# A change to a kernel

A Trainium2 kernel in raw Bass. Each change is traced through the code before it is run; then its result is given, and at the end why.

## The inputs

From the reference program:

~~~python
kernel_name = 'mk_gnn_ffn_d1_gnn_r8_e8e657'
~~~

The reference program's inputs, by name, type and shape:

~~~text
x: float32 [1250, 768]
src: int32 [40000]
dst: int32 [40000]
L0_gnn_W1: float32 [768, 1024]
L0_gnn_a_src1: float32 [4, 256]
L0_gnn_a_dst1: float32 [4, 256]
L0_gnn_b1: float32 [1024]
L0_gnn_g1: float32 [1024]
L0_gnn_be1: float32 [1024]
L0_gnn_Wr1: float32 [768, 1024]
L0_gnn_br1: float32 [1024]
L0_gnn_W2: float32 [1024, 768]
L0_gnn_a_src2: float32 [1, 768]
L0_gnn_a_dst2: float32 [1, 768]
L0_gnn_b2: float32 [768]
L0_gnn_g2: float32 [768]
L0_gnn_be2: float32 [768]
L0_gnn_Wr2: float32 [1024, 768]
L0_gnn_br2: float32 [768]
L0_ffn_Wqk: float32 [768, 1536]
L0_ffn_bqk: float32 [1536]
L0_ffn_Wv: float32 [3, 768, 256]
L0_ffn_bv: float32 [3, 256]
L0_ffn_conv_w: float32 [256, 1, 3]
L0_ffn_conv_b: float32 [256]
L0_ffn_glob: float32 [4, 256]
L0_ffn_pos_bias: float32 [64, 64]
L0_ffn_Wg1: float32 [768, 32]
L0_ffn_bg1: float32 [32]
L0_ffn_Wg2: float32 [32, 3]
L0_ffn_bg2: float32 [3]
L0_ffn_Wp: float32 [768, 768]
L0_ffn_bp: float32 [768]
~~~

## The kernel

This version passes the check below. Parts that the changes do not touch are left out, as marked.

~~~python
import concourse.bass as bass
# ... lines 2 to 7 stand in the diff
U16 = mybir.dt.uint16
ALU = mybir.AluOpType
ACT = mybir.ActivationFunctionType
AX = mybir.AxisListType
NODES, C_IN = 1250, 768
P = 128
NB = 10
NPAD = NB * P
KT = C_IN // P
HEADS, HID = 4, 256
HC = HEADS * HID
HKT = HC // P
EDGES, EDGE_P = 40000, 125
CHUNKS = EDGES // EDGE_P
# ... lines 22 to 26 left out
SLOPE = 0.2
ABSENT = -1.0e30
BANK = 512
class Chain:
    def __init__(self, eng, sem, links=0, turn=0):
        self.eng, self.sem, self.links, self.turn, self.n = eng, sem, links, turn, 0
    def __call__(self, instruction):
        instruction.then_inc(self.sem, 1)
        self.n += 1
        self.eng.wait_ge(self.sem, self.turn * self.links + self.n)
    def end(self):
        assert self.n == self.links, self.n
# ... lines 39 to 47 left out
    def sb(name, shape, dt):
        return ctx.enter_context(nc.sbuf_tensor(name, shape, dt))
# ... lines 50 to 55 left out
def blocks_by_two(eng):
    with eng.Fori(0, NB // 2) as turn:
        for u in (0, 1):
            yield turn * 2 + u, u, turn
def x_loads(b, u):
    return (b - u) * 8 + 16
def one_ahead(eng, early, late):
    early(0, 0)
    with eng.Fori(0, NB // 2 - 1) as turn:
        early(turn * 2 + 1, 1)
        late(turn * 2, 0)
        early(turn * 2 + 2, 0)
        late(turn * 2 + 1, 1)
# ... lines 69 to 71 left out
def count_edges(nc, src, dst, counts):
    with ExitStack() as ctx:
        sb, ps, sem = scope(nc, ctx)
# ... lines 75 to 91 left out
        sums_free, order = sem("sums_free"), sem("order0")
# ... lines 93 to 105 left out
        def _(pool):
# ... lines 107 to 118 left out
            pool.partition_all_reduce(span_all[0:EDGE_P, :], span[0:EDGE_P, :], EDGE_P,
                                      bass.bass_isa.ReduceOp.max).then_inc(span_reduced, 1)
        @block.vector
        def _(dve):
            link = Chain(dve, order)
# ... lines 124 to 137 left out
            end, start, groups, total = (row[0:1, i, :] for i in range(4))
# ... lines 139 to 148 left out
            dve.tensor_copy(table[0:1, 2, :], total).then_inc(table_ready, 1)
            dve.wait_ge(table_ready, 1)
            dve.wait_ge(ids_ready, 1)
            with dve.Fori(0, NB) as b:
                first, groups, before = bounds(dve, b)
                with dve.Fori(0, groups) as i:
                    turn = before + i
                    slot = dve.snap((turn % 2) * GROUP)
                    chunk = first_chunk(dve, first, i)
                    dve.wait_ge(slots_free, turn + 1)
# ... lines 159 to 167 left out
        def _(pe):
# ... lines 169 to 171 left out
            for b, u, _ in blocks_by_two(pe):
                first, groups, before = bounds(pe, b)
# ... lines 174 to 179 left out
                with pe.Fori(0, groups) as i:
                    turn = before + i
# ... lines 182 to 191 left out
        def _(act):
            act.sem_inc(sums_free, 2)
            act.wait_ge(table_ready, 1)
            for b, u, _ in blocks_by_two(act):
                first, groups, before = bounds(act, b)
                act.wait_ge(slots_free, before + groups + 2)
                act.activation(counts[:, bass.ds(b, 1), :], sums[u][:, 0:NPAD], ACT.Copy).then_inc(sums_free, 1)
def split_wait(eng, passed):
    eng.sem_inc(passed, 1)
def normalize(nc, dve, pool_sems, link, value, stats, out, width):
    stats_ready, root_ready, passed, count = pool_sems
# ... lines 203 to 206 left out
    split_wait(dve, passed)
    dve.bn_aggr(stats[:, 0:2], stats[:, 8:8 + 6 * n]).then_inc(stats_ready, 1)
    dve.wait_ge(root_ready, count)
    return dve.tensor_scalar(out, value, stats[:, 0:1], stats[:, 3:4], ALU.subtract, ALU.mult)
def root(nc, pool, stats, eps_half, chain):
    chain(pool.tensor_tensor(stats[:, 2:3], stats[:, 1:2], eps_half[:, 0:1], ALU.add))
    return pool.tensor_tensor(stats[:, 3:4], stats[:, 2:3], eps_half[:, 1:2], ALU.pow)
def project(nc, kt, heads, width, normalized, x, residual, w, w_skip, b_skip, a_src, a_dst, ident, ones, eps_half,
            xl, src_row, dst_col, skip):
    F, C = heads * width, kt * P
    PARTS = [(n, min(BANK, F - n)) for n in range(0, F, BANK)]
    with ExitStack() as ctx:
        sb, ps, sem = scope(nc, ctx)
        L = f"_p{heads}"
# ... lines 221 to 228 left out
        stats = [sb(f"stats{L}{u}", [P, 24], FP32) for u in (0, 1)]
# ... lines 230 to 233 left out
        ps_t = ps("ps_t" + L, [P, 2 * BANK])
# ... lines 235 to 237 left out
        (w_in, skip_w_in, rows_in, x_free, stats_ready, root_ready, pool_order, xn_ready, turned, xT_moved,
         product, product_free, skipped, skip_free, terms_done, diag_ready, row_ready, row_free, biased,
         out_ready, order, passed) = (
            sem(n + L) for n in (
# ... lines 242 to 244 left out
        x_in, res_in, skip_out = ([sem(f"{n}{L}{u}") for u in (0, 1)] for n in ("x_in", "res_in", "skip_out"))
        block = ctx.enter_context(nc.Block())
        def rows_of(dram, b):
            return dram[bass.ds(b, 1), :, :].rearrange("b p c -> (b p) c")
        @block.sync
        def _(sp):
            for b, u, _ in blocks_by_two(sp):
                sp.wait_ge(x_free, b + 1)
                sp.dma_start(xt[u][:, :], rows_of(x, b)).then_inc(x_in[u], 16)
                if res:
                    sp.wait_ge(out_ready, b + 1)
                    sp.dma_start(res[u][:, :], rows_of(residual, b)).then_inc(res_in[u], 16)
        @block.gpsimd
        def _(pool):
            pool.dma_start(skip_bias[:, :], b_skip.partition_broadcast(P)).then_inc(rows_in, 16)
            for i, a in enumerate((a_src, a_dst)):
                pool.dma_start(att[:, i, :], a.rearrange("h c -> (h c)").partition_broadcast(P)).then_inc(rows_in, 16)
            if normalized:
                for b, u, _ in blocks_by_two(pool):
                    chain = Chain(pool, pool_order, 1, b)
                    pool.wait_ge(stats_ready, b + 1)
                    root(nc, pool, stats[u], eps_half, chain).then_inc(root_ready, 1)
                    chain.end()
        @block.vector
        def _(dve):
# ... lines 270 to 272 left out
            dve.wait_ge(rows_in, 48)
            def norm(b, u):
                if not normalized:
                    return
                link = Chain(dve, order, 2, b)
                dve.wait_ge(x_in[u], x_loads(b, u))
                dve.wait_ge(turned, b + 1)
# ... lines 280 to 284 left out
            def finish(b, u):
                dve.wait_ge(product, b + 1)
                for h in range(heads):
                    for i in (0, 1):
                        last = dve.tensor_tensor_reduce(
                            out=unused[:, i, h, :], in0=ps_w[:, h * width:(h + 1) * width],
                            in1=att[:, i, h * width:(h + 1) * width], scale=1.0, scalar=0.0, op0=ALU.mult,
                            op1=ALU.add, accum_out=terms[u][:, i * heads + h:i * heads + h + 1])
                last.then_inc(terms_done, 1)
                dve.wait_ge(terms_done, b + 1)
                dve.tensor_copy(dst_col[:, bass.ds(b, 1), :], terms[u][:, heads:2 * heads].unsqueeze(1))
                for h in range(heads):
                    last = dve.tensor_scalar(diag[u][:, h, :], ident[:, :], terms[u][:, h:h + 1], None, ALU.mult)
                last.then_inc(diag_ready, 1)
                dve.wait_ge(skip_out[u], x_loads(b, u))
                dve.wait_ge(skipped, b + 1)
                last = dve.tensor_tensor(out[u][:, :], ps_s[:, 0:F], skip_bias[:, :], ALU.add)
                last.then_inc(skip_free, 1)
                if res:
                    dve.wait_ge(skip_free, b + 2)
                    dve.wait_ge(res_in[u], x_loads(b, u))
                    last = dve.tensor_tensor(out[u][:, :], out[u][:, :], res[u][:, :], ALU.add)
                    last.then_inc(out_ready, 1)
            one_ahead(dve, norm, finish)
        @block.scalar
        def _(act):
# ... lines 311 to 320 left out
            def move_xT(b, u):
                act.wait_ge(turned, b + 3)
                act.activation(xT[u][:, :, :], ps_t[:, 0:C].rearrange("p (k c) -> p k c", k=kt), ACT.Copy).then_inc(xT_moved, 1)
            def keep(b, u):
                act.wait_ge(terms_done, b + 1)
                act.activation(xl[:, bass.ds(b, 1), :], ps_w[:, 0:F].unsqueeze(1), ACT.Copy).then_inc(product_free, 1)
                act.wait_ge(row_ready, b + 1)
                act.activation(src_row[:, :, bass.ds(b * P, P)], ps_a[:, 0:heads * P].rearrange("p (h c) -> p h c", h=heads),
                               ACT.Copy).then_inc(row_free, 1)
# ... lines 330 to 333 left out
                act.dma_start(rows_of(skip, b), out[u][:, :]).then_inc(skip_out[u], 16)
# ... lines 335 to 338 left out
        def _(pe):
            pe.sem_inc(turned, 2)
            def transposes(b, u):
                if normalized:
                    pe.wait_ge(xn_ready, b + 1)
                else:
                    pe.wait_ge(x_in[u], x_loads(b, u))
                pe.wait_ge(xT_moved, b + 1)
                for k in range(kt):
                    last = pe.transpose(ps_t[:, k * P:(k + 1) * P], xn[u][:, k * P:(k + 1) * P], ident[:, :])
                last.then_inc(turned, 1)
                if not normalized:
                    pe.wait_ge(turned, b + 3)
                    pe.sem_inc(x_free, 1)
            def products(b, u):
                pe.wait_ge(xT_moved, b + 2)
                for to, of, free, done in ((ps_w, weights, product_free, product), (ps_s, skips, skip_free, skipped)):
                    pe.wait_ge(free, b + 1)
                    for n, wide in PARTS:
                        for k in range(kt):
                            last = pe.matmul(to[:, n:n + wide], xT[u][:, k, :], of[:, k, n:n + wide],
                                             start=(k == 0), stop=(k == kt - 1))
                    last.then_inc(done, 1)
                pe.wait_ge(diag_ready, b + 1)
                pe.wait_ge(row_free, b + 1)
                pe.matmul(ps_a[:, 0:heads * P], ones[:, :], diag[u][:, :, :].rearrange("p h c -> p (h c)"),
                          start=True, stop=True).then_inc(row_ready, 1)
            if not normalized:
                pe.sem_inc(x_free, 2)
# ... lines 368 to 379 stand in the diff
            for lag, step in steps:
                k = j - lag
                if first <= k < end:
                    step(turn * 2 + k // heads, k % heads, turn * UNITS + k, k % UNITS)
        peeled = -(-longest // UNITS)
        for turn in range(peeled):
            for j in range(UNITS):
                tick(turn, j, first=-turn * UNITS)
        with eng.Fori(peeled, NB // 2) as turn:
            for j in range(UNITS):
# ... lines 390 to 421 stand in the diff
        @block.sync
        def _(sp):
            for i, r in enumerate((bias, gain, shift)):
                sp.dma_start(rows[:, i, :], r.partition_broadcast(P)).then_inc(rows_in, 16)
            for u in (0, 1):
# ... lines 427 to 454 stand in the diff
            def edges(b):
                return counts[:, bass.ds(b, 1), :].rearrange("p b n -> p (b n)")
            def largest(b, head, unit, j):
                u, bu, c = j % 2, j // heads % 2, cols[j % 2]
                if head == 0:
# ... lines 460 to 518 stand in the diff
                bu = j // heads % 2
                dve.wait_ge(shifted_out, b + 1)
                dve.wait_ge(skip_in[bu], x_loads(b, bu))
                if relu:
                    last = dve.scalar_tensor_tensor(out=h[bu][:, :], in0=h[bu][:, :], scalar=0.0, in1=skip_t[bu][:, :],
                                                    op0=ALU.max, op1=ALU.add)
                else:
                    last = dve.tensor_tensor(h[bu][:, :], h[bu][:, :], skip_t[bu][:, :], ALU.add)
# ... lines 527 to 563 stand in the diff
                last.then_inc(turned, 1)
# ... lines 565 to 578 stand in the diff
        sb, ps, sem = scope(nc, ctx)
        xt = [sb(f"xt_n{u}", [P, C_IN], FP32) for u in (0, 1)]
        xn = [sb(f"xn_n{u}", [P, C_IN], FP32) for u in (0, 1)]
        stats = [sb(f"stats_n{u}", [P, 24], FP32) for u in (0, 1)]
        ps_t = [ps(f"ps_t_n{u}", [P, 2 * BANK]) for u in (0, 1)]
        x_free, stats_ready, root_ready, pool_order, xn_ready, turned, moved, order, passed = (
            sem(n + "_n") for n in ("x_free", "stats_ready", "root_ready", "pool_order", "xn_ready",
                                    "turned", "moved", "order", "passed"))
        x_in = [sem(f"x_in_n{u}") for u in (0, 1)]
        block = ctx.enter_context(nc.Block())
        @block.sync
        def _(sp):
            for b, u, _ in blocks_by_two(sp):
                sp.wait_ge(x_free, b + 1)
                sp.dma_start(xt[u][:, :], x[bass.ds(b, 1), :, :].rearrange("b p c -> (b p) c")).then_inc(x_in[u], 16)
        @block.gpsimd
        def _(pool):
            for b, u, _ in blocks_by_two(pool):
                chain = Chain(pool, pool_order, 1, b)
                pool.wait_ge(stats_ready, b + 1)
                root(nc, pool, stats[u], eps_half, chain).then_inc(root_ready, 1)
                chain.end()
        @block.vector
        def _(dve):
            dve.sem_inc(x_free, 2)
            for b, u, _ in blocks_by_two(dve):
                link = Chain(dve, order, 2, b)
                dve.wait_ge(x_in[u], x_loads(b, u))
                dve.wait_ge(turned, b + 1)
                normalize(nc, dve, (stats_ready, root_ready, passed, b + 1), link, xt[u][:, :], stats[u],
                          xn[u][:, :], C_IN).then_inc(xn_ready, 1)
                link.end()
# ... lines 611 to 613 left out
        def _(pe):
            pe.sem_inc(turned, 2)
            for b, u, _ in blocks_by_two(pe):
                pe.wait_ge(xn_ready, b + 1)
                pe.wait_ge(moved, b + 1)
                for k in range(KT):
                    last = pe.transpose(ps_t[u][:, k * P:(k + 1) * P], xn[u][:, k * P:(k + 1) * P], ident[:, :])
                last.then_inc(turned, 1)
        @block.scalar
        def _(act):
            act.sem_inc(moved, 2)
            for b, u, _ in blocks_by_two(act):
                act.wait_ge(turned, b + 3)
                act.activation(xnT[:, :, bass.ds(b * P, P)], ps_t[u][:, 0:C_IN].rearrange("p (k c) -> p k c", k=KT),
                               ACT.Copy).then_inc(moved, 1)
def choose_experts(nc, xnT, w1, b1, w2, b2, share):
    with ExitStack() as ctx:
        sb, ps, sem = scope(nc, ctx)
# ... lines 632 to 635 left out
        hidden = sb("gate_hidden", [GATE, NPAD], FP32)
        gate = sb("gate", [P, NB, EXPERTS], FP32)
        expd = sb("gate_exp", [P, NB, EXPERTS], FP32)
        largest, total = sb("gate_max", [P, NB, 1], FP32), sb("gate_sum", [P, NB, 1], FP32)
        keep = sb("gate_keep", [P, NB, EXPERTS], FP32)
        above = sb("gate_above", [P, 6, NB], FP32)
        ps_h = ps("ps_hidden", [GATE, 3 * BANK])
        ps_g = ps("ps_gate", [P, BANK])
        loaded, hidden_done, hidden_ready, logits_done, shifted, exp_ready, order = (
# ... lines 645 to 654 left out
        def _(pe):
            pe.wait_ge(loaded, 64)
            for n in range(0, NPAD, BANK):
                wide = min(BANK, NPAD - n)
# ... lines 659 to 668 left out
        def _(act):
            act.wait_ge(hidden_done, 1)
            act.activation(hidden[:, :], ps_h[:, 0:NPAD], ACT.Relu, bias=gate_b1[:, :]).then_inc(hidden_ready, 1)
            for i in (0, 1):
                act.wait_ge(shifted, i + 1)
                act.activation(expd[:, :, :], gate[:, :, :], ACT.Exp).then_inc(exp_ready, 1)
        @block.vector
        def _(dve):
            link = Chain(dve, order)
            def of(t):
# ... lines 679 to 684 left out
            dve.tensor_tensor(gate[:, :, :], gate[:, :, :], of(largest), ALU.subtract).then_inc(shifted, 1)
            dve.wait_ge(exp_ready, 1)
# ... lines 687 to 698 left out
            dve.tensor_tensor(gate[:, :, :], gate[:, :, :], of(largest), ALU.subtract).then_inc(shifted, 1)
            dve.wait_ge(exp_ready, 2)
# ... lines 701 to 704 left out
def run_experts(nc, xnT, wqk, bqk, wv, bv, conv_w, conv_b, share, ident, y):
# ... lines 706 to 708 left out
    with ExitStack() as ctx:
        sb, ps, sem = scope(nc, ctx)
# ... lines 711 to 721 left out
        cols = [sb(f"softmax{u}", [P, 4], FP32) for u in (0, 1)]
# ... lines 723 to 732 left out
        def _(sp):
# ... lines 734 to 739 left out
            with sp.Fori(0, EXPERTS) as e:
                sp.wait_ge(values_done, e + 1)
                for g in (0, 1):
                    sp.dma_start(w[:, g, :, :], wqk.rearrange("(k p) (g e c) -> g p k e c", p=P, g=2, e=EXPERTS)
                                 [g, :, :, bass.ds(e, 1), :].rearrange("p k e c -> p k (e c)")).then_inc(w_in, 16)
# ... lines 745 to 760 left out
        def _(pe):
# ... lines 762 to 764 left out
            with pe.Fori(0, EXPERTS) as e:
                pe.wait_ge(w_in, (e + 1) * 48)
                for i in range(2 * CT):
                    g, c = divmod(i, CT)
                    to = (ps_a, ps_b)[i % 2]
# ... lines 770 to 773 left out
                    for n in range(0, NPAD, BANK):
                        wide = min(BANK, NPAD - n)
# ... lines 776 to 787 left out
                def score(i):
                    pe.wait_ge(a_free, e * (NB + CT) + CT + i + 1)
                    for n in range(0, (i + 1) * P, BANK):
                        wide = min(BANK, (i + 1) * P - n)
# ... lines 792 to 795 left out
                def turn(i):
# ... lines 797 to 819 left out
        def _(act):
# ... lines 821 to 824 left out
            with act.Fori(0, EXPERTS) as e:
                for i in range(2 * CT):
                    g, c = divmod(i, CT)
                    of, free = ((ps_a, a_free), (ps_b, b_free))[i % 2]
                    bias = qk_bias[:, g, bass.ds(e, 1), c:c + 1].rearrange("p e c -> p (e c)")
                    act.wait_ge(projected, e * MINE + i + 1)
                    if g == 0:
                        act.activation(raw[:, c, 1:NODES + 1], of[:, 0:NODES], ACT.Identity, bias=bias).then_inc(free, 1)
                        act.wait_ge(free, e * (NB + CT) + 2)
                        act.activation(qT[:, c, 0:NODES], raw[:, c, 0:NODES], ACT.Identity,
                                       scale=taps[:, bass.ds(e, 1), c, 0:1].rearrange("p e t -> p (e t)"),
                                       bias=tap_bias[:, bass.ds(e, 1), c:c + 1].rearrange("p e c -> p (e c)")
                                       ).then_inc(q_tap, 1)
                    else:
                        act.activation(kT[:, c, :], of[:, 0:NPAD], ACT.Identity, bias=bias).then_inc(free, 1)
                for i in range(NB):
                    wide = (i + 1) * P
                    act.wait_ge(max_ready, e * NB + i + 1)
                    act.activation(prob[i % 2][:, 0:wide], ps_a[:, 0:wide], ACT.Exp, scale=SCALE,
                                   bias=cols[i % 2][:, 1:2], accum_out=cols[i % 2][:, 2:3]).then_inc(prob_ready, 1)
                    act.wait_ge(prob_ready, e * NB + i + 1)
                    act.sem_inc(a_free, 1)
                    act.wait_ge(turned, e * NB + i + 1)
                    act.activation(prob_T[i % 2][:, 0:i + 1, :], ps_b[:, 0:wide].rearrange("p (s t) -> p s t", t=P),
                                   ACT.Copy).then_inc(b_free, 1)
        @block.vector
        def _(dve):
            dve.wait_ge(loaded, 64)
            dve.wait_ge(consts, 2)
            with dve.Fori(0, EXPERTS) as e:
# ... lines 855 to 864 left out
                for b in range(NB):
                    dve.wait_ge(projected, e * MINE + 2 * CT + b + 1)
                    dve.tensor_tensor(v[:, b, :], ps_y[b % 2][:, 0:HD],
                                      v_bias[:, bass.ds(e, 1), :].rearrange("p e c -> p (e c)"), ALU.add).then_inc(v_ready, 1)
                    dve.wait_ge(v_ready, e * NB + b + 1)
                    dve.sem_inc(y_free, 1)
                def softmax_max(i):
                    c = cols[i % 2]
                    dve.wait_ge(scored, e * NB + i + 1)
                    dve.tensor_tensor(ps_a[:, i * P:(i + 1) * P], ps_a[:, i * P:(i + 1) * P], future[:, :],
                                      ALU.add).then_inc(masked, 1)
# ... lines 876 to 878 left out
                    dve.tensor_scalar(c[:, 1:2], c[:, 0:1], -SCALE, None, ALU.mult).then_inc(max_ready, 1)
                def take(i):
                    c = cols[i % 2]
                    dve.wait_ge(summed, e * NB + i + 1)
                    dve.reciprocal(c[:, 3:4], c[:, 2:3]).then_inc(order, 1)
                    dve.wait_ge(order, e * 3 * NB + LINKS[i][1])
                    dve.tensor_tensor(c[:, 3:4], c[:, 3:4], share[:, bass.ds(e, 1), i:i + 1].rearrange("p e b -> p (e b)"),
                                      ALU.mult).then_inc(order, 1)
                    dve.wait_ge(order, e * 3 * NB + LINKS[i][1] + 1)
                    dve.tensor_scalar(y[:, i, bass.ds(e * HD, HD)], ps_y[i % 2][:, 0:HD], c[:, 3:4], None,
                                      ALU.mult).then_inc(taken, 1)
                    dve.wait_ge(taken, e * NB + i + 1)
                    dve.sem_inc(y_free, 1)
# ... lines 892 to 897 left out
def project_out(nc, y, w, bias, x, ident, out):
    PARTS = [(n, min(BANK, C_IN - n)) for n in range(0, C_IN, BANK)]
    with ExitStack() as ctx:
        sb, ps, sem = scope(nc, ctx)
        weights = sb("out_weights", [P, KT, C_IN], FP32)
        bias_row = sb("out_bias", [P, C_IN], FP32)
# ... lines 904 to 907 left out
        ps_t, ps_o = ps("ps_t_o", [P, 2 * BANK]), [ps(f"ps_o_o{u}", [P, 2 * BANK]) for u in (0, 1)]
        loaded, y_ready, turned, moved, product, taken, out_ready = (
            sem(n + "_o") for n in ("loaded", "y_ready", "turned", "moved", "product", "taken", "out_ready"))
        x_in, stored = ([sem(f"{n}_o{u}") for u in (0, 1)] for n in ("x_in", "stored"))
        block = ctx.enter_context(nc.Block())
        def rows_of(dram, b):
            return dram[bass.ds(b, 1), :, :].rearrange("b p c -> (b p) c")
        @block.sync
        def _(sp):
            sp.dma_start(weights[:, :, :], w.rearrange("(k p) n -> p k n", p=P)).then_inc(loaded, 16)
            sp.dma_start(bias_row[:, :], bias.partition_broadcast(P)).then_inc(loaded, 16)
            for u in (0, 1):
                sp.sem_inc(stored[u], 16)
            for b, u, _ in blocks_by_two(sp):
                sp.wait_ge(out_ready, b + 1)
                sp.dma_start(xt[u][:, :], rows_of(x, b)).then_inc(x_in[u], 16)
        @block.gpsimd
        def _(pool):
            for b, u, _ in blocks_by_two(pool):
                pool.wait_ge(turned, b + 1)
                pool.tensor_copy(yt[u][:, :], y[:, bass.ds(b, 1), :].rearrange("p b c -> p (b c)")).then_inc(y_ready, 1)
        @block.tensor
        def _(pe):
            pe.sem_inc(turned, 2)
            def transposes(b, u):
                pe.wait_ge(y_ready, b + 1)
                pe.wait_ge(moved, b + 1)
                for k in range(KT):
                    last = pe.transpose(ps_t[:, k * P:(k + 1) * P], yt[u][:, k * P:(k + 1) * P], ident[:, :])
                last.then_inc(turned, 1)
            def products(b, u):
                pe.wait_ge(moved, b + 2)
                pe.wait_ge(taken, b + 1)
                for n, wide in PARTS:
                    for k in range(KT):
                        last = pe.matmul(ps_o[u][:, n:n + wide], yT[u][:, k, :], weights[:, k, n:n + wide],
# ... lines 944 to 948 left out
        def _(act):
            act.sem_inc(moved, 1)
            act.sem_inc(product, 2)
            def move_yT(b, u):
                act.wait_ge(turned, b + 3)
                act.wait_ge(product, b + 1)
                act.activation(yT[u][:, :, :], ps_t[:, 0:C_IN].rearrange("p (k c) -> p k c", k=KT), ACT.Copy).then_inc(moved, 1)
            def store(b, u):
                act.wait_ge(out_ready, b + 3)
                act.dma_start(rows_of(out, b), out_t[u][:, :]).then_inc(stored[u], 16)
# ... lines 959 to 962 left out
        def _(dve):
            dve.sem_inc(taken, 2)
            dve.sem_inc(out_ready, 2)
            dve.wait_ge(loaded, 32)
            for b, u, _ in blocks_by_two(dve):
                dve.wait_ge(stored[u], x_loads(b, u))
                dve.wait_ge(product, b + 3)
                dve.tensor_tensor(out_t[u][:, :], ps_o[u][:, 0:C_IN], bias_row[:, :], ALU.add).then_inc(taken, 1)
                dve.wait_ge(taken, b + 3)
                dve.wait_ge(x_in[u], x_loads(b, u))
                dve.tensor_tensor(out_t[u][:, :], out_t[u][:, :], xt[u][:, :], ALU.add).then_inc(out_ready, 1)
def gnn_then_experts(nc, x, src, dst, W1, a_src1, a_dst1, b1, g1, be1, Wr1, br1, W2, a_src2, a_dst2, b2, g2, be2,
                     Wr2, br2, Wqk, bqk, Wv, bv, conv_w, conv_b, Wg1, bg1, Wg2, bg2, Wp, bp, out):
    def blocks(dram):
        return dram.rearrange("(b p) c -> b p c", p=P)
    x, out = blocks(x), blocks(out)
    skip1, h1, skip2, x2 = (blocks(nc.dram_tensor(name, [NPAD, c], FP32).ap()) for name, c in (
# ... lines 980 to 986 stand in the diff
            def _(pool):
                pool.memset(ident[:, :], 0.0).then_inc(cleared, 1)
# ... lines 989 to 994 stand in the diff
        with ExitStack() as graph:
            g_sb, _, _ = scope(nc, graph)
            counts = g_sb("counts", [P, NB, NPAD], U16)
            count_edges(nc, src, dst, counts)
            for (layer, kt, heads, width, feats, residual, w, a_src, a_dst, bias, gain, shift, w_skip, b_skip, skip,
                 result) in (
                    (1, KT, HEADS, HID, x, None, W1, a_src1, a_dst1, b1, g1, be1, Wr1, br1, skip1, h1),
                    (2, HKT, 1, C_IN, h1, x, W2, a_src2, a_dst2, b2, g2, be2, Wr2, br2, skip2, x2)):
                with ExitStack() as one:
                    l_sb, _, _ = scope(nc, one)
                    xl = l_sb(f"xl{layer}", [P, NB, heads * width], FP32)
                    src_row = l_sb(f"src_row{layer}", [P, heads, NPAD], FP32)
# ... lines 1007 to 1013 stand in the diff
        y = sb("y", [P, NB, C_IN], FP32)
        turn_tokens(nc, x2, ident, eps_half, xnT)
        choose_experts(nc, xnT, Wg1, bg1, Wg2, bg2, share)
        run_experts(nc, xnT, Wqk, bqk, Wv, bv, conv_w, conv_b, share, ident, y)
        project_out(nc, y, Wp, bp, x2, ident, out)
_INS = (["x", "src", "dst"] + ["L0_gnn_" + n for n in (
    "W1", "a_src1", "a_dst1", "b1", "g1", "be1", "Wr1", "br1", "W2", "a_src2", "a_dst2", "b2", "g2", "be2", "Wr2",
    "br2")] + ["L0_ffn_" + n for n in ("Wqk", "bqk", "Wv", "bv", "conv_w", "conv_b", "Wg1", "bg1", "Wg2", "bg2",
                                       "Wp", "bp")])
def kernel(**inputs):
    import numpy as np
    import concourse.bacc as bacc
    from concourse.bass_utils import run_bass_kernel_spmd
    nc = bacc.Bacc("TRN2", target_bir_lowering=False, num_devices=1)
    arrays, args = {}, []
    for name in _INS:
        a = np.ascontiguousarray(inputs[name])
        if name == "x":
            a = np.pad(a, ((0, NPAD - NODES), (0, 0)))
# ... lines 1033 to 1036 left out
    args.append(nc.dram_tensor("out_0", (NPAD, C_IN), FP32, kind="ExternalOutput").ap())
# ... lines 1038 to 1040 left out
~~~

## The check

Each version is built for the chip and then run in the instruction-level simulator with its race detector on. The run must end, and the outputs must be finite and agree with the reference within bounds. A version can fail by a data race, a semaphore race, a deadlock, NaN or inf, wrong values, a read of memory that it has not written, or a refusal by the build. The simulator fills memory that was never written with NaN and refuses most reads of bytes that still belong to an earlier tile.

## Change 1, to the kernel above

~~~diff
--- before.py
+++ after.py
@@ -2,6 +2,7 @@
 from concourse import mybir
 from contextlib import ExitStack
 FP32 = mybir.dt.float32
+FP32R = mybir.dt.float32r
 FP16 = mybir.dt.float16
 BF16 = mybir.dt.bfloat16
 I32 = mybir.dt.int32
@@ -368,12 +369,17 @@
             pe.wait_ge(w_in, 16 * kt)
             pe.wait_ge(skip_w_in, 16 * kt)
             one_ahead(pe, transposes, products)
+def split_products(a, b):
+    if len(a) == 1:
+        return [(a[0], b[0])]
+    return [(a[0], b[0]), (a[0], b[1]), (a[1], b[0])]
 def attend(nc, heads, width, relu, counts, xl, src_row, dst_col, bias, gain, shift, eps_half, ident, skip, out):
     UNITS = 2 * heads
     F = heads * width
-    PARTS = [(n, min(BANK, width - n)) for n in range(0, width, BANK)]
-    PAIR = 2 if heads > 1 else 1
-    TAKES = heads // PAIR
+    BANKS = -(-F // BANK)
+    PER_UNIT = -(-width // BANK)
+    PER_BANK = max(1, BANK // width)
+    SPLIT = len(xl) == 2
     def staged(eng, steps):
         longest = max(lag for lag, _ in steps)
         def tick(turn, j, first=-longest, end=UNITS):
@@ -390,32 +396,41 @@
                 tick(turn, j)
         for j in range(UNITS, UNITS + longest):
             tick(NB // 2 - 1, j)
+    def banks_done(head):
+        if heads == 1:
+            return range(BANKS)
+        return [head // PER_BANK] if head % PER_BANK == PER_BANK - 1 else []
+    def rows_of(dram, b):
+        return dram[bass.ds(b, 1), :, :].rearrange("b p c -> (b p) c")
     with ExitStack() as ctx:
         sb, ps, sem = scope(nc, ctx)
         L = f"_{heads}"
         rows = sb("rows" + L, [P, 3, F], FP32)
         bias_row, gain_row, shift_row = (rows[:, i, :] for i in range(3))
-        slope_dst = sb("slope_dst" + L, [P, NB, heads], FP32)
         absent = [sb(f"absent{L}{u}", [P, NPAD], FP32) for u in (0, 1)]
         present = [sb(f"present{L}{u}", [P, NPAD], FP32) for u in (0, 1)]
-        leaky = [sb(f"leaky{L}{u}", [P, NPAD], FP32) for u in (0, 1)]
+        steep = [sb(f"steep{L}{u}", [P, NPAD], FP32) for u in (0, 1)]
+        flat = [sb(f"flat{L}{u}", [P, NPAD], FP32) for u in (0, 1)]
         weight = [sb(f"weight{L}{u}", [P, NPAD], FP32) for u in (0, 1)]
-        weight_T = [sb(f"weight_T{L}{u}", [P, NB, P], FP32) for u in (0, 1)]
-        cols = [sb(f"cols{L}{u}", [P, 4], FP32) for u in (0, 1)]
+        weight_T = [[sb(f"weight_T{part}{L}{u}", [P, NB, P], FP32R if SPLIT else FP32)
+                     for part in range(len(xl))] for u in (0, 1)]
+        cols = [sb(f"cols{L}{u}", [P, 5], FP32) for u in (0, 1)]
         total, inverse = sb("total" + L, [P, UNITS], FP32), sb("inverse" + L, [P, UNITS], FP32)
         h = [sb(f"h{L}{u}", [P, F], FP32) for u in (0, 1)]
         skip_t = [sb(f"skip_t{L}{u}", [P, F], FP32) for u in (0, 1)]
         stats = [sb(f"stats{L}{u}", [P, 24], FP32) for u in (0, 1)]
         ps_t = [ps(f"ps_t{L}{u}", [P, 3 * BANK]) for u in (0, 1)]
         ps_o = ps("ps_o" + L, [P, 2 * BANK])
-        (rows_in, slopes_ready, absent_ready, present_ready, scaled, leaky_ready, exp_ready, weight_ready,
-         turned, T_ready, summed, sums_free, order_max, order_take, order_stats, passed, stats_ready,
-         root_ready, scaled_out, gained, shifted_out, h_free, pool_order, h_ready) = (
+        (rows_in, absent_ready, present_ready, order_max, max_ready, steep_ready, flat_ready, larger_ready,
+         weight_ready, order_total, inverse_ready, turned, high_ready, T_ready, summed, sums_free, biased,
+         order_stats, passed, stats_ready, pool_order, root_ready, scaled_out, gained, shifted_out, h_free,
+         h_ready) = (
             sem(n + L) for n in (
-                "rows_in", "slopes_ready", "absent_ready", "present_ready", "scaled", "leaky_ready",
-                "exp_ready", "weight_ready", "turned", "T_ready", "summed", "sums_free", "order_max",
-                "order_take", "order_stats", "passed", "stats_ready", "root_ready", "scaled_out", "gained",
-                "shifted_out", "h_free", "pool_order", "h_ready"))
+                "rows_in", "absent_ready", "present_ready", "order_max", "max_ready", "steep_ready",
+                "flat_ready", "larger_ready", "weight_ready", "order_total", "inverse_ready", "turned",
+                "high_ready", "T_ready", "summed", "sums_free", "biased", "order_stats", "passed",
+                "stats_ready", "pool_order", "root_ready", "scaled_out", "gained", "shifted_out", "h_free",
+                "h_ready"))
         skip_in = [sem(f"skip_in{L}{u}") for u in (0, 1)]
         h_out = [sem(f"h_out{L}{u}") for u in (0, 1)]
         block = ctx.enter_context(nc.Block())
@@ -427,28 +442,40 @@
                 sp.sem_inc(h_out[u], 16)
             for b, u, _ in blocks_by_two(sp):
                 sp.wait_ge(h_free, b + 1)
-                sp.dma_start(skip_t[u][:, :], skip[bass.ds(b, 1), :, :].rearrange("b p c -> (b p) c")).then_inc(skip_in[u], 16)
+                sp.dma_start(skip_t[u][:, :], rows_of(skip, b)).then_inc(skip_in[u], 16)
                 sp.wait_ge(h_ready, b + 1)
-                sp.dma_start(out[bass.ds(b, 1), :, :].rearrange("b p c -> (b p) c"), h[u][:, :]).then_inc(h_out[u], 16)
+                sp.dma_start(rows_of(out, b), h[u][:, :]).then_inc(h_out[u], 16)
             for u in (0, 1):
                 sp.wait_ge(h_out[u], 16 * (NB // 2 + 1))
         @block.gpsimd
         def _(pool):
             pool.wait_ge(rows_in, 48)
-            for b, u, _ in blocks_by_two(pool):
-                chain = Chain(pool, pool_order, 1, b)
+            def finish(b, u, then_bias):
+                chain = Chain(pool, pool_order, 3, b)
                 pool.wait_ge(stats_ready, b + 1)
-                root(nc, pool, stats[u], eps_half, chain).then_inc(root_ready, 1)
+                chain(root(nc, pool, stats[u], eps_half, chain))
+                chain(pool.tensor_tensor(stats[u][:, 4:5], stats[u][:, 0:1], stats[u][:, 3:4], ALU.mult))
                 chain.end()
+                pool.tensor_tensor(stats[u][:, 5:6], stats[u][:, 4:5], eps_half[:, 2:3], ALU.mult).then_inc(root_ready, 1)
                 pool.wait_ge(scaled_out, b + 1)
                 pool.tensor_tensor(h[u][:, :], h[u][:, :], gain_row, ALU.mult).then_inc(gained, 1)
                 pool.wait_ge(gained, b + 1)
                 pool.tensor_tensor(h[u][:, :], h[u][:, :], shift_row, ALU.add).then_inc(shifted_out, 1)
+                then_bias()
+            def add_bias(b, u):
+                pool.wait_ge(sums_free, (b + 2) * BANKS)
+                pool.tensor_tensor(h[u][:, :], h[u][:, :], bias_row, ALU.add).then_inc(biased, 1)
+            add_bias(0, 0)
+            with pool.Fori(0, NB // 2 - 1) as turn:
+                for u in (0, 1):
+                    b = turn * 2 + u
+                    finish(b, u, lambda: add_bias(b + 1, 1 - u))
+            finish(NB - 2, 0, lambda: add_bias(NB - 1, 1))
+            finish(NB - 1, 1, lambda: None)
         @block.vector
         def _(dve):
             dve.sem_inc(h_free, 2)
-            dve.sem_inc(sums_free, TAKES)
-            dve.tensor_scalar(slope_dst[:, :, :], dst_col[:, :, :], SLOPE, None, ALU.mult).then_inc(slopes_ready, 1)
+            dve.sem_inc(flat_ready, 2)
             dve.wait_ge(rows_in, 48)
             def term(b, head):
                 return dst_col[:, bass.ds(b, 1), head:head + 1].rearrange("p b h -> p (b h)")
@@ -460,59 +487,57 @@
                     dve.tensor_scalar(absent[bu][:, :], edges(b), 0.0, ABSENT, ALU.is_equal, ALU.mult).then_inc(absent_ready, 1)
                     dve.wait_ge(absent_ready, b + 1)
                     split_wait(dve, passed)
+                dve.wait_ge(flat_ready, unit + 1)
+                split_wait(dve, passed)
                 dve.tensor_tensor_reduce(out=present[u][:, :], in0=src_row[:, head, :], in1=absent[bu][:, :],
                                          scale=1.0, scalar=2 * ABSENT, op0=ALU.add, op1=ALU.max,
                                          accum_out=c[:, 0:1]).then_inc(present_ready, 1)
                 dve.wait_ge(present_ready, unit + 1)
-                dve.scalar_tensor_tensor(out=c[:, 1:2], in0=c[:, 0:1], scalar=-1.0, in1=term(b, head),
-                                         op0=ALU.mult, op1=ALU.subtract).then_inc(order_max, 1)
-                dve.wait_ge(order_max, unit + 1)
-                dve.scalar_tensor_tensor(out=c[:, 2:3], in0=c[:, 1:2], scalar=SLOPE, in1=c[:, 1:2],
-                                         op0=ALU.mult, op1=ALU.min)
-            def leak(b, head, unit, j):
+                link = Chain(dve, order_max, 2, unit)
+                link(dve.scalar_tensor_tensor(out=c[:, 1:2], in0=c[:, 0:1], scalar=-1.0, in1=term(b, head),
+                                              op0=ALU.mult, op1=ALU.subtract))
+                link(dve.scalar_tensor_tensor(out=c[:, 2:3], in0=c[:, 1:2], scalar=SLOPE, in1=c[:, 1:2],
+                                              op0=ALU.mult, op1=ALU.min))
+                link.end()
+                dve.tensor_tensor(c[:, 3:4], term(b, head), c[:, 2:3], ALU.add)
+                dve.scalar_tensor_tensor(out=c[:, 4:5], in0=term(b, head), scalar=SLOPE, in1=c[:, 2:3],
+                                         op0=ALU.mult, op1=ALU.add).then_inc(max_ready, 1)
+            def larger(b, head, unit, j):
                 u = j % 2
-                dve.wait_ge(scaled, unit + 1)
-                dve.scalar_tensor_tensor(out=leaky[u][:, :], in0=present[u][:, :], scalar=term(b, head),
-                                         in1=leaky[u][:, :], op0=ALU.add, op1=ALU.max).then_inc(leaky_ready, 1)
+                dve.wait_ge(flat_ready, unit + 3)
+                dve.tensor_tensor(flat[u][:, :], steep[u][:, :], flat[u][:, :], ALU.max).then_inc(larger_ready, 1)
             def weigh(b, head, unit, j):
                 u = j % 2
-                dve.wait_ge(exp_ready, unit + 1)
-                dve.scalar_tensor_tensor(out=weight[u][:, :], in0=weight[u][:, :], scalar=1.0, in1=edges(b),
+                dve.wait_ge(turned, unit + 1)
+                dve.wait_ge(larger_ready, unit + 1)
+                dve.scalar_tensor_tensor(out=weight[u][:, :], in0=flat[u][:, :], scalar=1.0, in1=edges(b),
                                          op0=ALU.mult, op1=ALU.mult, accum_out=total[:, j:j + 1]).then_inc(weight_ready, 1)
-            def take(b, head, unit, j):
-                if head % PAIR != PAIR - 1:
+            def invert(b, head, unit, j):
+                if head != heads - 1 and head % PER_BANK != PER_BANK - 1:
                     return
-                bu, first, n = j // heads % 2, j - PAIR + 1, b * TAKES + head // PAIR
-                dve.wait_ge(summed, unit + 3)
-                dve.tensor_scalar(inverse[:, first:j + 1], total[:, first:j + 1], 1e-16, None, ALU.add).then_inc(order_take, 1)
-                dve.wait_ge(order_take, n * 2 + 1)
-                dve.reciprocal(inverse[:, first:j + 1], inverse[:, first:j + 1]).then_inc(order_take, 1)
-                dve.wait_ge(order_take, n * 2 + 2)
-                if head == PAIR - 1:
-                    dve.wait_ge(h_out[bu], x_loads(b, bu))
-                for i in range(PAIR):
-                    at = (head - PAIR + 1 + i) * width
-                    last = dve.scalar_tensor_tensor(out=h[bu][:, at:at + width], in0=ps_o[:, at:at + width],
-                                                    scalar=inverse[:, first + i:first + i + 1],
-                                                    in1=bias_row[:, at:at + width], op0=ALU.mult, op1=ALU.add)
-                last.then_inc(sums_free, 1)
-                if head == heads - 1:
-                    dve.wait_ge(sums_free, b * TAKES + 2 * TAKES)
-                    n = -(-F // BANK)
-                    part = F // n
-                    for i in range(n):
-                        last = dve.bn_stats(stats[bu][:, 8 + 6 * i:14 + 6 * i], h[bu][:, i * part:(i + 1) * part])
-                    last.then_inc(order_stats, 1)
-                    dve.wait_ge(order_stats, b + 1)
-                    split_wait(dve, passed)
-                    dve.bn_aggr(stats[bu][:, 0:2], stats[bu][:, 8:8 + 6 * n]).then_inc(stats_ready, 1)
-            def scale(b, head, unit, j):
+                n = min(PER_BANK, heads)
+                first, turn = j - n + 1, b * (heads // n) + head // n
+                dve.wait_ge(weight_ready, unit + 3)
+                dve.tensor_scalar(inverse[:, first:j + 1], total[:, first:j + 1], 1e-16, None, ALU.add).then_inc(order_total, 1)
+                dve.wait_ge(order_total, turn + 1)
+                dve.reciprocal(inverse[:, first:j + 1], inverse[:, first:j + 1]).then_inc(inverse_ready, 1)
+            def low_part(b, head, unit, j):
+                u = j % 2
+                dve.wait_ge(high_ready, unit + 1)
+                dve.tensor_tensor(weight_T[u][1][:, :, :], ps_t[u][:, 0:NPAD].rearrange("p (s d) -> p s d", d=P),
+                                  weight_T[u][0][:, :, :], ALU.subtract).then_inc(T_ready, 1)
+            def statistics(b, head, unit, j):
                 if head != heads - 1:
                     return
                 bu = j // heads % 2
-                dve.wait_ge(root_ready, b + 1)
-                dve.tensor_scalar(h[bu][:, :], h[bu][:, :], stats[bu][:, 0:1], stats[bu][:, 3:4],
-                                  ALU.subtract, ALU.mult).then_inc(scaled_out, 1)
+                dve.wait_ge(biased, b + 1)
+                part = F // BANKS
+                for i in range(BANKS):
+                    last = dve.bn_stats(stats[bu][:, 8 + 6 * i:14 + 6 * i], h[bu][:, i * part:(i + 1) * part])
+                last.then_inc(order_stats, 1)
+                dve.wait_ge(order_stats, b + 1)
+                split_wait(dve, passed)
+                dve.bn_aggr(stats[bu][:, 0:2], stats[bu][:, 8:8 + 6 * BANKS]).then_inc(stats_ready, 1)
             def close(b, head, unit, j):
                 if head != heads - 1:
                     return
@@ -527,37 +552,60 @@
                 last.then_inc(h_ready, 1)
                 dve.wait_ge(h_ready, b + 1)
                 dve.sem_inc(h_free, 1)
-            if heads > 1:
-                staged(dve, [(6, close), (5, scale), (4, take), (2, weigh), (0, largest), (1, leak)])
+            if SPLIT:
+                staged(dve, [(2, larger), (0, largest), (2, weigh), (3, low_part), (2, invert), (4, statistics), (6, close)])
             else:
-                staged(dve, [(5, close), (4, take), (2, weigh), (0, largest), (1, leak), (4, scale)])
+                staged(dve, [(2, larger), (0, largest), (2, weigh), (7, close), (2, invert), (5, statistics)])
         @block.scalar
         def _(act):
             act.sem_inc(T_ready, 2)
-            act.wait_ge(slopes_ready, 1)
-            def scaled_sum(b, head, unit, j):
+            act.sem_inc(sums_free, BANKS)
+            act.sem_inc(weight_ready, 2)
+            def exponentials(b, head, unit, j):
                 u = j % 2
-                act.wait_ge(present_ready, unit + 1)
-                act.activation(leaky[u][:, :], present[u][:, :], ACT.Identity, scale=SLOPE,
-                               bias=slope_dst[:, bass.ds(b, 1), head:head + 1].rearrange("p b h -> p (b h)")).then_inc(scaled, 1)
-            def exponential(b, head, unit, j):
-                u = j % 2
-                act.wait_ge(turned, unit + 1)
-                act.wait_ge(leaky_ready, unit + 1)
-                act.activation(weight[u][:, :], leaky[u][:, :], ACT.Exp, bias=cols[u][:, 2:3]).then_inc(exp_ready, 1)
+                act.wait_ge(max_ready, unit + 1)
+                act.activation(steep[u][:, :], present[u][:, :], ACT.Exp, bias=cols[u][:, 3:4]).then_inc(steep_ready, 1)
+                act.wait_ge(weight_ready, unit + 1)
+                act.activation(flat[u][:, :], present[u][:, :], ACT.Exp, bias=cols[u][:, 4:5], scale=SLOPE).then_inc(flat_ready, 1)
             def move_T(b, head, unit, j):
                 u = j % 2
-                act.wait_ge(summed, unit + 1)
+                act.wait_ge(summed, unit * PER_UNIT + PER_UNIT)
                 act.wait_ge(turned, unit + 3)
-                act.activation(weight_T[u][:, :, :], ps_t[u][:, 0:NPAD].rearrange("p (s d) -> p s d", d=P), ACT.Copy).then_inc(T_ready, 1)
-            staged(act, [(3, move_T), (0, scaled_sum), (1, exponential)])
+                act.activation(weight_T[u][0][:, :, :], ps_t[u][:, 0:NPAD].rearrange("p (s d) -> p s d", d=P),
+                               ACT.Copy).then_inc(high_ready if SPLIT else T_ready, 1)
+            def take(b, head, unit, j):
+                bu = j // heads % 2
+                for i, bank in enumerate(banks_done(head)):
+                    act.wait_ge(summed, unit * PER_UNIT + 2 * PER_UNIT + i + 1)
+                    if i == 0:
+                        act.wait_ge(inverse_ready, b * (heads // min(PER_BANK, heads)) + head // PER_BANK + 1)
+                    if bank == 0:
+                        act.wait_ge(h_out[bu], x_loads(b, bu))
+                    at, end = bank * BANK, min(F, bank * BANK + BANK)
+                    for n in range(at, end, min(width, end - at)):
+                        wide = min(width, end - at)
+                        unit_at = j - head + n // width
+                        last = act.activation(h[bu][:, n:n + wide], ps_o[:, n:n + wide], ACT.Identity,
+                                              scale=inverse[:, unit_at:unit_at + 1])
+                    last.then_inc(sums_free, 1)
+            def scale(b, head, unit, j):
+                if head != heads - 1:
+                    return
+                bu = j // heads % 2
+                act.wait_ge(root_ready, b + 1)
+                act.activation(h[bu][:, :], h[bu][:, :], ACT.Identity, scale=stats[bu][:, 3:4],
+                               bias=stats[bu][:, 5:6]).then_inc(scaled_out, 1)
+            if SPLIT:
+                staged(act, [(3, move_T), (4, take), (0, exponentials), (5, scale)])
+            else:
+                staged(act, [(3, move_T), (4, take), (0, exponentials), (6, scale)])
         @block.tensor
         def _(pe):
             pe.sem_inc(turned, 2)
-            pe.sem_inc(summed, 2)
+            pe.sem_inc(summed, 2 * PER_UNIT)
             def turn_weights(b, head, unit, j):
                 u = j % 2
-                pe.wait_ge(weight_ready, unit + 1)
+                pe.wait_ge(weight_ready, unit + 3)
                 pe.wait_ge(T_ready, unit + 1)
                 for s in range(NB):
                     last = pe.transpose(ps_t[u][:, s * P:(s + 1) * P], weight[u][:, s * P:(s + 1) * P], ident[:, :])
@@ -565,14 +613,17 @@
             def sum_up(b, head, unit, j):
                 u = j % 2
                 pe.wait_ge(T_ready, unit + 3)
-                if head % PAIR == 0:
-                    pe.wait_ge(sums_free, b * TAKES + head // PAIR + 1)
-                for n, w in PARTS:
+                for i, n in enumerate(range(0, width, BANK)):
+                    at = head * width + n
+                    w = min(BANK, width - n)
+                    if at % BANK == 0:
+                        pe.wait_ge(sums_free, b * BANKS + at // BANK + 1)
+                    pairs = split_products(weight_T[u], xl)
                     for s in range(NB):
-                        last = pe.matmul(ps_o[:, head * width + n:head * width + n + w], weight_T[u][:, s, :],
-                                         xl[:, s, head * width + n:head * width + n + w],
-                                         start=(s == 0), stop=(s == NB - 1))
-                last.then_inc(summed, 1)
+                        for k, (of, to) in enumerate(pairs):
+                            last = pe.matmul(ps_o[:, at:at + w], of[:, s, :], to[:, s, at:at + w],
+                                             start=(s == 0 and k == 0), stop=(s == NB - 1 and k == len(pairs) - 1))
+                    last.then_inc(summed, 1)
             staged(pe, [(2, turn_weights), (3, sum_up)])
 def turn_tokens(nc, x, ident, eps_half, xnT):
     with ExitStack() as ctx:
@@ -980,7 +1031,7 @@
         ("skip1", HC), ("h1", HC), ("skip2", C_IN), ("x2", C_IN)))
     with ExitStack() as ctx:
         sb, _, sem = scope(nc, ctx)
-        ident, ones, eps_half = sb("ident", [P, P], FP32), sb("ones", [P, P], FP32), sb("eps_half", [P, 2], FP32)
+        ident, ones, eps_half = sb("ident", [P, P], FP32), sb("ones", [P, P], FP32), sb("eps_half", [P, 3], FP32)
         cleared = sem("cleared")
         with nc.Block() as block:
             @block.gpsimd
@@ -989,6 +1040,7 @@
                 pool.memset(ones[:, :], 1.0)
                 pool.memset(eps_half[:, 0:1], LN_EPS)
                 pool.memset(eps_half[:, 1:2], -0.5)
+                pool.memset(eps_half[:, 2:3], -1.0)
                 pool.wait_ge(cleared, 1)
                 pool.affine_select(out=ident[:, :], in_=ident[:, :], compare_op=ALU.not_equal, fill=1.0, base=0,
                                    pattern=[[-1, P]], channel_multiplier=1)
@@ -1007,7 +1059,7 @@
                     dst_col = l_sb(f"dst_col{layer}", [P, NB, heads], FP32)
                     project(nc, kt, heads, width, layer == 1, feats, residual, w, w_skip, b_skip, a_src, a_dst,
                             ident, ones, eps_half, xl, src_row, dst_col, skip)
-                    attend(nc, heads, width, layer == 1, counts, xl, src_row, dst_col, bias, gain, shift,
+                    attend(nc, heads, width, layer == 1, counts, [xl], src_row, dst_col, bias, gain, shift,
                            eps_half, ident, skip, result)
         xnT = sb("xnT", [P, KT, NPAD], FP32)
         share = sb("share", [P, EXPERTS, NB], FP32)
~~~

### Trace

1. Hunks in order.
 - FP32R is a new dtype name, used only if SPLIT.
 - `split_products` returns a single pair for a one-part operand.
 - `attend` head: BANKS, PER_UNIT, PER_BANK and SPLIT replace PARTS, PAIR and TAKES. `banks_done` and `rows_of` are new.
 - Buffers: `slope_dst` and `leaky` go. `steep` and `flat` come, `cols` widens to 5, `weight_T` becomes a list. Semaphores are renamed.
 - Sync: the same loads and stores through `rows_of`.
 - Pool: `finish` and `add_bias` write stats columns 4 and 5 and `h`.
 - Vector: `largest`, `larger`, `weigh`, `invert`, `low_part`, `statistics`, and a new stage order.
 - Scalar: two exponentials, `move_T`, `take` (reads `ps_o`, writes `h`), `scale`.
 - Tensor: waits and increments per bank part.
 - Setup: `eps_half` gets a third column, memset to -1.0. The call passes `[xl]`.

2. Constants. `[xl]` gives SPLIT False in both layers. Layer 1 (heads 4, width 256): F 1024, BANKS 2, PER_UNIT 1, PER_BANK 2, UNITS 8. Layer 2 (heads 1, width 768): F 768, BANKS 2, PER_UNIT 2, PER_BANK 1, UNITS 2. Both take the `else` lists: Vector `[(2, larger), (0, largest), (2, weigh), (7, close), (2, invert), (5, statistics)]`, Scalar `[(3, move_T), (4, take), (0, exponentials), (6, scale)]`.

3. Does the exponential change stay correct and finite? Column 3 is dst+c2 and column 4 is SLOPE*dst+c2, with c2 = -leaky(max). The larger of the two exps equals exp(leaky - max), and both arguments are at most 0. For a row with no edges, present is -1e30 and c2 is 0.2f*1e30 rounded. With 0.2f = (2^26+1)/5 * 2^-26 and mantissa 13234890, the product's remainder mod 2^24 is 2646978, below half, so c2 is rounded down. A fused affine gives a negative argument, exp 0; separate roundings give exp(0)=1. Either times a zero count is 0, so no NaN arises here.

4. Buffer reuse in `exponentials`. `largest(unit)` waits `flat_ready` at unit+1, which with 2 preset means exponentials(unit-2), so `present` and `cols` are free. `steep` is rewritten after `max_ready` of unit. Vector issues larger(unit-2) before largest(unit), and each Vector wait and completion is in queue order. `flat` waits `weight_ready` unit+1, i.e. weigh(unit-2). `larger` waits only the flat exponential; steep precedes it on Scalar's strict FIFO. Columns 1 and 2 of `cols` are each followed by a link of the chain, whose count is 2. These hold.

5. Pool chain: `chain(root(...))` adds root's inner link, its outer link and the product, three in all, matching `Chain(..., 3, b)`. stats 5 = -mean*rstd, and `scale` computes h*rstd + that. `eps_half[:, 2:3]` is memset before use in the setup block. Legal SBUF operands for Pool.

6. PSUM `ps_o`. Layer 1: head 0 starts bank 0 and waits `sums_free` >= 2b+1; head 1 shares the bank without a wait, in disjoint columns, its group opened after head 0's closed. Layer 2: at=0 and at=512 each wait, 2b+1 and 2b+2. `take` waits summed: unit*2+4+i+1, preset 4, so it reads each bank after its part. For layer 2 bank 0, n runs 0 only, width 512; bank 1 is width 256, `n // width` = 0, so the scale column is j. Values line up.

7. Layer 1 ring on `h`. take of block b, head 1, is unit 4b+1, Scalar tick 4b+5. It needs the store of block b-2: scale(b-2) is at tick 4(b-2)+3+6 = 4b+1, and close(b-2) at Vector tick 4b+2. Both lie earlier than what they serve. Layer 1 moves on.

8. Layer 2: is `inverse` safe with only two columns? invert(2) is at Vector tick 4 and rewrites column 0, which take(0) reads at Scalar tick 4. Vector's waits up to there are exp(2) (Scalar tick 2), turned of unit 0, and its own `weight_ready`. None follows take(0). Nothing orders the write after the read, so this is a possible data race. Layer 1 rewrites a column 8 units later, after an exponential issued behind the take, and is ordered.

9. Layer 2: ring on `h` with two slots. Scalar's longest lag is 6, so 3 turns are peeled. Tick 6 is Fori turn 3, j=0: k=-4 gives `take` of b=6-4=2, bu=0; k=-6 gives `scale` of b=0. List order puts take(2) before scale(0).
 take(2), bank 0: `act.wait_ge(h_out[bu], x_loads(b, bu))` waits h_out[0] >= 2*8+16 = 32. `sp.sem_inc(h_out[u], 16)` gives 16; the other 16 is the store of block 0.
 That store follows `sp.wait_ge(h_ready, b + 1)`, i.e. `h_ready` >= 1, incremented by close(0). close(0) does `dve.wait_ge(shifted_out, b + 1)` = 1. Pool increments it after `pool.wait_ge(scaled_out, b + 1)` = 1. `scaled_out` is incremented only by scale(0), which stands behind take(2) in Scalar's stream.

10. Could another increment free it? `h_out[0]` has no other source: its preset is 16 and block 1 stores to `h_out[1]`. The value stays 16. Scalar waits at tick 6 for ever; Pool waits `scaled_out`; Vector stops at statistics(1), tick 6, since add_bias(1) follows finish(0). The cycle is independent of timing.

11. Remaining: Vector's `close` at lag 7 and Tensor's steps add nothing that breaks the cycle. Column growth in SBUF is one swap of two [P, NPAD] buffers for four, 10 KiB per partition.

12. Ranking. The cycle take(2) -> h_out -> close(0) -> scale(0) in layer 2 is certain on every schedule. The `inverse` reuse is a race that a detector could report slightly sooner, but it is the possible fault rather than the certain one. The forecast is that the run does not end: a deadlock in the second graph layer.

Verdict before the run: it deadlocks (chance of passing: 3 in 100).

### Result

The version failed with a data race.

~~~text
RaceCondition: Single-core race (core 0)
READ(inverse_1) without proper synchronization with prior op WRITE(inverse_1) which is DVE instruction #1581, but this READ is only synchronized with DVE instructions through #1568.
Prior Instruction I-3520 : DVE Reciprocal wait:S[order_total_1]>=3 out=[dt.float32@inverse_1_set:[[2, 128], [1, 1]]] in=[dt.float32@inverse_1_set:[[2, 128], [1, 1]]]  update:S[inverse_ready_1]++1
Current Instruction I-3796 : ACT Activation wait:S[h_out_10]>=16 out=[dt.float32@h_10_set:[[768, 128], [1, 512]]] in=[dt.float32@ps_o_1_set:[[1024, 128], [1, 512]], 0, dt.float32@inverse_1_set:[[2, 128], [1, 1]], 0] func=ActivationFunctionType.Identity  update:S[sums_free_1]++1
~~~

## Trying a fix

Step 8 found it: the WRITE, order_total_1>=3, is the reciprocal of invert(2); the READ, h_out_10>=16, is take(0), both on column 0 of inverse_1. invert(2) must follow take(0). Step 9's ring on h, still hidden, needs scale(0) ahead of take(2).

~~~diff
--- before.py
+++ after.py
@@ -556,5 +556,5 @@
                 staged(dve, [(2, larger), (0, largest), (2, weigh), (3, low_part), (2, invert), (4, statistics), (6, close)])
             else:
-                staged(dve, [(2, larger), (0, largest), (2, weigh), (7, close), (2, invert), (5, statistics)])
+                staged(dve, [(2, larger), (0, largest), (2, weigh), (7, close), (5, statistics), (3, invert)])
         @block.scalar
         def _(act):
@@ -599,5 +599,5 @@
                 staged(act, [(3, move_T), (4, take), (0, exponentials), (5, scale)])
             else:
-                staged(act, [(3, move_T), (4, take), (0, exponentials), (6, scale)])
+                staged(act, [(6, scale), (3, move_T), (4, take), (0, exponentials)])
         @block.tensor
         def _(pe):
~~~

In layer 2, invert(b) now follows statistics(b-2), whose biased wait rests on Pool's sums_free wait for both banks of take(b-2). It still precedes take(b) by a tick. With scale(b-2) ahead of take(b), close(b-2) and its store can free h. Layer 1 keeps slack, and no count or buffer changes. The risk is a cycle across engines in the tighter layer 2 schedule, or a later fault not yet reached; a pass is likelier than not. Chance of passing: 77 in 100.

The patched version passed the check.

The run confirms that the patched lists remove the reported race and end; nothing ran on a chip. The order is real: `invert(b)` follows `statistics(b-2)`, whose `biased` wait rests on `take(b-2)`. It gives up one tick of `invert`'s lead over `take`, and `invert` itself has no wait for `take`: the order rests on `statistics` standing before it in the list. Neither hunk was tested alone. The unused `SPLIT` list still has `invert` before `statistics`, so `heads == 1` would need the same mend.

## Why change 1 failed

A write to a reused slot needs synchronization with the last read of it, and the message applies that rule across engines. In the run `invert(2)` wrote before `take(0)` read, so the message names the write as the prior operation. Before the change Vector's own `take` both wrote and read `inverse`, with waits on `order_take` between, so no other engine read it. The race could give wrong values on a chip too, since the Trainium skill's architecture overview says engines run independently and meet only through semaphores.

The ring on `h` has its own rule: an engine must issue its own share of the work that frees a slot before it waits for that slot. In the original kernel Vector listed `scale` before `take` with four heads, and with one head `scale` at the same lag as `take`, one block after the other.

The trace in hindsight. Step 8 found the missing order, and step 12 set it below the deadlock as "the possible fault rather than the certain one". But the lack of order is in the program, fixed by a `UNITS` of 2 and the waits ahead of `invert`. Both accesses stand at tick 4, while the cycle of step 9 needs tick 6, so the race was met first.

That cycle recounts correctly, but no run showed it, because the race stopped the check. The patched version lacks it: `(6, scale)` heads the Scalar list, so at tick 6 `scale(0)` precedes `take(2)`. Step 8's account of layer 1 also holds.

To carry over. When a consumer moves to another engine and the slots of its buffer are reused, look for a wait, or a chain of waits through other engines, that orders each slot's next write after the last read of its old value. In a forecast of what the check reports, a missing order met at an earlier tick outranks a deadlock that lies further on.
